# A change to a kernel

A Trainium2 kernel in raw Bass. Each change is traced through the code before it is run; then its result is given, and at the end why.

## The inputs

From the reference program:

~~~python
kernel_name = 'mk_xattn_ffn_d4_seqx_r8_a664a6'
~~~

The reference program's inputs, by name, type and shape:

~~~text
x: float32 [8, 128, 128]
ctx_1024: float32 [8, 128, 128]
mask_Bx1xSxS2_bk0: bool [8, 1, 128, 128]
L0_xattn_Wq: float32 [128, 128]
L0_xattn_Wk: float32 [128, 128]
L0_xattn_Wv: float32 [128, 128]
L0_xattn_Wo: float32 [128, 128]
L0_ffn_Ws: float32 [128, 8]
L0_ffn_bs: float32 [8]
L0_ffn_W1: float32 [8, 128, 512]
L0_ffn_b1: float32 [8, 512]
L0_ffn_W2: float32 [8, 512, 128]
L0_ffn_b2: float32 [8, 128]
L1_xattn_W_q: float32 [128, 128]
L1_xattn_W_k: float32 [128, 128]
L1_xattn_W_v: float32 [128, 128]
L1_xattn_W_proj: float32 [128, 128]
L1_xattn_b_proj: float32 [128]
L1_ffn_w_gate: float32 [384, 128]
L1_ffn_w_up: float32 [384, 128]
L1_ffn_w_down: float32 [128, 384]
L2_xattn_Wq: float32 [128, 128]
L2_xattn_bq: float32 [128]
L2_xattn_Wkv: float32 [128, 256]
L2_xattn_bkv: float32 [256]
L2_xattn_Wo: float32 [128, 128]
L2_xattn_bo: float32 [128]
L2_ffn_centroids: float32 [8, 128]
L2_ffn_ln_g: float32 [8, 128]
L2_ffn_ln_b: float32 [8, 128]
L2_ffn_W1: float32 [8, 128, 512]
L2_ffn_b1: float32 [8, 512]
L2_ffn_W2: float32 [8, 512, 128]
L2_ffn_b2: float32 [8, 128]
L3_xattn_Wq: float32 [16, 128, 8]
L3_xattn_bq: float32 [16, 8]
L3_xattn_Wk: float32 [16, 128, 8]
L3_xattn_bk: float32 [16, 8]
L3_xattn_Wv: float32 [16, 128, 8]
L3_xattn_bv: float32 [16, 8]
L3_xattn_Wo: float32 [128, 128]
L3_xattn_bo: float32 [128]
L3_ffn_routers: float32 [4, 128, 16]
L3_ffn_W1: float32 [16, 128, 512]
L3_ffn_W2: float32 [16, 512, 128]
~~~

## The kernel

This version passes the check below. Parts that the changes do not touch are left out, as marked.

~~~python
import concourse.bass as bass
from concourse import mybir
from contextlib import ExitStack
F32 = mybir.dt.float32
BF16 = mybir.dt.bfloat16
I32 = mybir.dt.int32
U32 = mybir.dt.uint32
U8 = mybir.dt.uint8
ALU = mybir.AluOpType
ACT = mybir.ActivationFunctionType
AX = mybir.AxisListType
P = 128
# ... lines 13 to 25 left out
SB = 32
# ... lines 27 to 29 left out
GD = B * P // SB // NS
NB = GD * NS
NG = GS + GD
NG8 = E8 * SB // P + GD
# ... lines 34 to 66 left out
        self.before, self.par = before, par
# ... lines 68 to 73 left out
M1 = Mix(2, "relu", E8, NG8, B, None, 5, 1, 1, 0)
MC = [Mix(3, "silu", E16, NG, B + NG8 + NG * i, None, 7, 2, 1 + i, 1 + i) for i in range(NT)]
TIE = -(2.0 ** -25)
def build(nc, a, out):
    ctx = ExitStack()
    with ctx:
        def sb(name, shape, dt=F32):
            return ctx.enter_context(nc.sbuf_tensor(name, shape, dt))
        sems = {}
        def S(name):
            if name not in sems:
                sems[name] = ctx.enter_context(nc.semaphore(name))
            return sems[name]
        def due(n):
            return not (isinstance(n, int) and n <= 0)
        x = sb("x", [P, B, D])
        xn = sb("xn", [P, B, D])
        xnT = sb("xnT", [P, B * P])
        ctxT = sb("ctxT", [P, B * P])
        KT = sb("KT", [P, 2, B, P])
        Va = sb("Va", [P, B, H, DH + 1])
        Qa = sb("Qa", [P, 2, P])
        Mp = sb("Mp", [P, H, ROWS])
        rs = sb("rs", [P, H])
        o_sb = sb("o_sb", [P, D])
        oT = sb("oT", [P, P])
        scr = sb("scr", [P, 3 * QC * B * P])
        PT = [scr[:, 0:2048].rearrange("p (c n) -> p c n", c=2), scr[:, 6144:8192].rearrange("p (c n) -> p c n", c=2)]
        QT = scr[:, 2048:4096].rearrange("p (c b q) -> p c b q", c=2, b=B)
        Km = scr[:, 4096:6144].rearrange("p (u c v k) -> p u c v k", u=KB, c=2, v=2)
        hot = scr[:, 4096:8192].bitcast(BF16).rearrange("p (e b s) -> p e b s", e=E8, b=B)
        probs = scr[:, 4096:5120].rearrange("p (b e k) -> p b e k", b=B, e=E8)
        prob1 = probs[:, :, :, 0]
        same = scr[:, 9152:9216].bitcast(BF16)
        above = scr[:, 8192:8704].bitcast(BF16)
        tv = scr[:, 8704:8704 + E8 * B * 5 // 2].bitcast(BF16).rearrange("p (e b n) -> p e b n", e=E8, b=B)
        prest = scr[:, 8896:8896 + B * E8].rearrange("p (e b) -> p e b", e=E8)
        ties = scr[:, 8960:8960 + 3 * B * E8].rearrange("p (n b e) -> p n b e", n=3, b=B)
        brow = scr[0:2 * 8, 4096:4096 + P].rearrange("p (h r) -> p h r", h=HC)
        craw = scr[:, 0:B * D].rearrange("p (b d) -> p b d", b=B)
        fill = sb("fill", [P, B, P], BF16)
        spareb = fill[:, 0:4, :].rearrange("p b k -> p (b k)")
        unmasked = sb("unmasked", [P, B], BF16)
        eps1 = sb("eps1", [P, B])
        mask8 = sb("mask8", [P, B, P], U8)
        wq = sb("wq", [P, 4, H, ROWS])
        wk = sb("wk", [P, 4, H, ROWS])
        wv = sb("wv", [P, 4, D])
        wo = sb("wo", [P, 4, D])
        bcol = sb("bcol", [P, 8, 2])
        bv = sb("bv", [P, 2, D])
        bo = sb("bo", [P, 3, D])
        ident = sb("ident", [P, P])
        identb = sb("identb", [P, P], BF16)
        tri = sb("tri", [P, P], BF16)
        ones = sb("ones", [P, P])
        onesb = sb("onesb", [P, P], BF16)
        hmask = sb("hmask", [P, HC])
        hmask4 = sb("hmask4", [P, HV])
        hmask2 = sb("hmask2", [P, 2])
        ind = sb("ind", [P, 2, 2, HC * P], BF16)
        half = sb("half", [P, B])
        spare = sb("spare", [P, 1])
        stats = sb("stats", [P, B, 6])
        mv = sb("mv", [P, B, 2])
        rstd = sb("rstd", [P, B])
        big = sb("big", [P, 4 * E8 * F])
        wraw = big[:, 2 * E8 * F:2 * E8 * F + 1280].rearrange("p (n d) -> p n d", n=10)
        wqr = big[:, 2 * E8 * F + 1280:2 * E8 * F + 2432].rearrange("p (n k) -> p n k", n=3)
        W1 = {0: big[:, 0:E8 * F], 2: big[:, 2 * E8 * F:3 * E8 * F], 3: big[:, 0:E16 * F]}
        W2 = {0: big[:, E8 * F:2 * E8 * F], 2: big[:, 3 * E8 * F:4 * E8 * F], 3: big[:, E16 * F:2 * E16 * F]}
        b1r = sb("b1r", [P, E8, F])
        b2r = sb("b2r", [P, E8, D])
        nb1 = sb("nb1", [P, FC + 1, E8])
        nbd = scr[:, 8320:8320 + GD * (FC + 1) * NS].rearrange("p (q c u) -> p q c u", q=GD, c=FC + 1)
        b28 = sb("b28", [E8, D])
        b2p = sb("b2p", [E8, D])
        lnT = sb("lnT", [P, 2, E8])
        b8 = sb("b8", [E8, F])
        e8w = sb("e8w", [E8, 3, D])
        rw = sb("rw", [P, 2, E8])
        rw16 = sb("rw16", [P, NT, E16])
        bs8 = sb("bs8", [P, E8])
        lg = sb("lg", [P, NG * E16])
        lt = sb("lt", [P, NG * E16])
        ohb = sb("ohb", [P, (NG + 1) * E16], BF16)
        r1 = sb("r1", [P, NG])
        wtop = sb("wtop", [P, NG])
        erev = sb("erev", [P, E16])
        c1 = sb("c1", [P, E16])
        blocks = sb("blocks", [P, E16 + 1])
        before = sb("before", [P, E16 + 1])
        own = sb("own", [P, P], BF16)
        slotf = sb("slotf", [P, NG])
# ... lines 168 to 173 stand in the diff
        rowi = sb("rowi", [P, NG], I32)
        groups = sb("groups", [P, NG], BF16)
        far = sb("far", [P, E16])
        blank = sb("blank", [P, 2, NG], BF16)
        jcmp = scr[0:1, 7040:7040 + NB * E16].rearrange("p (j e) -> p j e", j=NB)
        bef = sb("bef", [1, NB])
        be = sb("be", [1, NB], I32)
        lane = sb("lane", [P, NG], BF16)
        lanesx = sb("lanesx", [P, P, NG], BF16)
        keepT = lanesx[:, :, :].rearrange("p s b -> p (s b)")[:, 0:B * P].rearrange("p (b q) -> p b q", b=B)
        group = sb("group", [P, NG])
        tok2 = sb("tok2", [P, B, 2], BF16)
        w3 = sb("w3", [P, NG, 3], BF16)
        wrest = sb("wrest", [P, NG])
        tok = sb("tok", [P, NG], I32)
        wslot = sb("wslot", [P, NG])
        xs = sb("xs", [P, 2, D])
        xsT = sb("xsT", [P, 2, P])
        hb = sb("hb", [P, F])
        oU = hb
        hs = sb("hs", [P, F])
        hT = sb("hT", [P, F])
        ys = sb("ys", [P, 2, D])
        kv = sb("kv", [P, len(BITS)], I32)
        kvm = sb("kvm", [P, WHOLE])
        lowf = sb("lowf", [P, 2])
        tbits = sb("tbits", [P, 4], I32)
        low, base, delta, cand = (tbits[:, n:n + 1] for n in range(4))
        cnt = sb("cnt", [P, 1])
        enough = sb("enough", [P, 1], BF16)
        idx = sb("idx", [P, E8], I32)
        idxf = sb("idxf", [P, E8])
        rv = sb("rv", [P, E8])
        xn2 = scr[:, 2048:3072].rearrange("p (b d) -> p b d", b=B)
        toki = scr[:, 0:B * P].bitcast(I32)
        tokf = scr[:, 1024:1024 + B * P]
        oh = scr[:, 2048:4096].rearrange("p (a t) -> p a t", a=2)
        ohT = scr[0:E8, 1024:1024 + B * P]
        b1z = hT[:, 0:FC * E8 * (2 * E8 - 1)].rearrange("p (c e z) -> p c e z", c=FC, e=E8)
        lnz = hs[:, 0:E8 * (2 * E8 - 1)].rearrange("p (e z) -> p e z", e=E8)
        b1rows = hb[0:E8, :]
        KTf = KT[:, :, :, :].rearrange("p c b k -> p (c b k)")
        W1d = [KTf[:, 0:2 * F], KTf[:, 2 * F:4 * F], scr[:, 7296:7296 + 2 * F],
               b2r[:, :, :].rearrange("p e d -> p (e d)")]
        W1x = [KTf[:, 0:2 * F], KTf[:, 2 * F:4 * F], x[:, :, :].rearrange("p b d -> p (b d)"),
               b2r[:, :, :].rearrange("p e d -> p (e d)")]
        W2d = [b1r[:, 2 * n:2 * n + 2, :].rearrange("p u f -> p (u f)") for n in range(4)]
        xsg = scr[:, 0:1024].rearrange("p (a d) -> p a d", a=XG)
        ysg = scr[:, 1024:1024 + NG * D].rearrange("p (a d) -> p a d", a=NG)
        yt = scr[:, 3072:4096].rearrange("p (b d) -> p b d", b=B)
        lane1 = scr[:, 4096:4608].bitcast(BF16).rearrange("p (s b) -> p s b", b=B)
        hsg = scr[:, 4608:5632].rearrange("p (a f) -> p a f", a=2)
        hTg = scr[:, 5632:6656].rearrange("p (a f) -> p a f", a=2)
        group1 = scr[:, 6656:6656 + B * NG // 2].bitcast(BF16).rearrange("p (b g) -> p b g", b=B)
        tokg = scr[:, 6720:6720 + B * NG].bitcast(BF16).rearrange("p (b n g) -> p b n g", b=B, n=2)
        rows = scr[:, 0:NG * RW].rearrange("p (g c) -> p g c", g=NG)
        lanen = scr[:, 3120:3888].bitcast(BF16).rearrange("p (s b) -> p s b", b=NG)
        groupn = scr[:, 3888:3960].bitcast(BF16).rearrange("p (b g) -> p b g", b=NG)
        fromg = scr[:, 3960:4104].bitcast(BF16).rearrange("p (b n g) -> p b n g", b=NG, n=2)
        wg = scr[:, 4104:4320].bitcast(BF16).rearrange("p (b g n) -> p b g n", b=NG, n=3)
        offs = sb("offs", [P, 2, NG])
        zrow = sb("zrow", [P, 2, 2 * NG], BF16)
        padrow = sb("padrow", [P, RW])
        ids = sb("ids", [P, B, RW - 2 * D])
        padded = sb("padded", [P, NG])
        xn_d = nc.dram_tensor("xn_d", (B * P + P, D), F32, kind="Internal").ap()
        ya_d = nc.dram_tensor("ya_d", (B * P + NG * P, D), F32, kind="Internal").ap()
        yb_d = nc.dram_tensor("yb_d", (B * P + NG * P, D), F32, kind="Internal").ap()
        xr_d = nc.dram_tensor("xr_d", (B * P + P, RW), F32, kind="Internal").ap()
        y0_d = nc.dram_tensor("y0_d", (NG * P + P, RW), F32, kind="Internal").ap()
        y1_d = nc.dram_tensor("y1_d", (NG * P + P, RW), F32, kind="Internal").ap()
        rows_from = [xr_d, y0_d, y1_d, y0_d]
        rows_to = [y0_d, y1_d, y0_d]
        wqT = sb("wqT", [P, 3, QF])
        wqTf = wqT[:, :, :].rearrange("p n k -> p (n k)")
        ranked = wqTf[:, 0:NG * E16]
        erevn = wqTf[:, NG * E16:2 * NG * E16].rearrange("p (b e) -> p b e", b=NG)
        wsc = sb("wsc", [P, 36])
        wrc = sb("wrc", [P, 36])
        am = sb("am", [P, 7])
        qs = sb("qs", [P, 4, 2])
        qo = sb("qo", [P, 3, 2])
        QG, QU, QV = (scr[:, QC * B * P * n:QC * B * P * (n + 1)].rearrange("p (c t) -> p c t", c=QC) for n in range(3))
        PAIRS = [slice(2 * c, 2 * c + 2) for c in range(QC)]
        GU = [(0, 0, 0), (1, 2, 0), (2, 4, 0), (0, 1, 1), (1, 3, 1), (2, 5, 1)]
        magic, unmagic = wrc[:, 0:1], wrc[:, 1:2]
        psum = ctx.enter_context(nc.psum_tensor("psum", [P, 8, 512], F32))
        bank = [psum[:, n, :] for n in range(8)]
        Mpf = Mp[:, :, :].rearrange("p h r -> p (h r)")
        def turned(i):
            return bank[2 if i == B - 1 else 7]
        def outs(i):
            return bank[3 if i == B - 1 else 7]
        VB = {2: 0, 3: 1}
        OB = {1: 0, 2: 1, 3: 2}
        WU = 4
        def pair(u):
            return psum[:, u:u + 2, :].rearrange("p a n -> p (a n)")
        PAD = [("wq", 0, 0), ("wk", 0, 1), ("wq", 2, 2), ("wk", 2, 3), ("wq", 3, 4), ("wk", 3, 5)]
        def pool_rstd(pool, link, n, i):
            t = slice(PARTS[n][i].start, PARTS[n][i].stop)
            pool.wait_ge(S("var_ready"), part(n, i))
            if n == XL[1]:
                link(pool, pool.tensor_tensor(rstd[:, t], mv[:, t, 1], eps1[:, t], ALU.add))
            else:
                link(pool, pool.tensor_scalar(rstd[:, t], mv[:, t, 1], EPS, None, ALU.add))
# ... lines 280 to 290 stand in the diff
                        pool.wait_ge(S(f"weights_ps{c}"), n0 + i - KB + 1)
                    pool.tensor_tensor(Km[:, i % KB, c, :, :], KT[:, c, i, :].unsqueeze(1).to_broadcast([P, 2, P]),
                                       hmask2[:, :].unsqueeze(2).to_broadcast([P, 2, P]), ALU.mult
                                       ).then_inc(S(f"km_ready{c}"), 1)
        def act_xnT(act, m):
            for n in range(2):
                act.wait_ge(S("xnT_ps"), 2 * m + n + 1)
                act.activation(xnT[:, 512 * n:512 * n + 512], bank[n], ACT.Copy).then_inc(S("xnT_copied"), 1)
        def act_attention(act, L):
            n0 = B * L
            def copies(dst, src_sem, done, row, which):
                for n in which:
                    h, c = n // 2, n % 2
                    act.wait_ge(S(src_sem), 4 * L + n + 1)
                    act.activation(dst[:, c, 4 * h:4 * h + 4, :].rearrange("p b k -> p (b k)"), bank[4 + n],
                                   ACT.Identity, bias=bcol[:, row, c:c + 1]).then_inc(S(done), 1)
            def exp(i, c):
                act.wait_ge(S(f"weights_ps{c}"), n0 + i + 1)
                if i > 1:
                    act.wait_ge(S(f"av_ps{c}"), n0 + i - 1)
                act.activation(PT[i % 2][:, c, :], pair(WU), ACT.Exp, scale=SCALE
                               ).then_inc(S(f"exp{c}"), 1)
            def copy_oU(i):
                act.wait_ge(S("av_ps1"), n0 + i + 1)
                if i > 0:
                    act.wait_ge(S("avs_ps"), n0 + i)
                act.activation(oU[:, :], bank[6], ACT.Copy).then_inc(S("oU_copied"), 1)
            def copy_oT(i):
                act.wait_ge(S("oT_ps"), n0 + i + 1)
                act.activation(oT[:, :], outs(i)[:, 0:P], ACT.Copy).then_inc(S("oT_copied"), 1)
            copies(KT, "k_ps", "k_copied", 4 + L, range(4))
            for n in range(2):
                act.wait_ge(S("xnT_ps"), 2 * XT[L] + n + 1)
                act.activation(xnT[:, 512 * n:512 * n + 512], bank[6 * n], ACT.Copy).then_inc(S("xnT_copied"), 1)
                copies(QT, "q_ps", "q_copied", L, range(2 * n, 2 * n + 2))
            for i in range(B + 2):
                if 1 < i < B:
                    copy_oT(i - 2)
                if i < B:
                    exp(i, 0)
                if 0 < i <= B:
                    copy_oU(i - 1)
                if i >= B:
                    copy_oT(i - 2)
                if i < B:
                    exp(i, 1)
        def tile_stats(dve, tiles, src):
            for b in tiles:
                last = dve.bn_stats(stats[:, b, :], src[:, b, :])
            return last
        def part_variance(dve, link, n, i, last):
            link(dve, last)
            for b in PARTS[n][i]:
                last = dve.bn_aggr(mv[:, b, :], stats[:, b, :])
            last.then_inc(S("var_ready"), 1)
        def normalise_tiles(dve, n, i, src, dst, tiles):
            dve.wait_ge(S("rstd_ready"), part(n, i))
            for b in tiles:
                dve.tensor_scalar(dst[:, b, :], src[:, b, :], mv[:, b, 0:1], rstd[:, b:b + 1],
                                  ALU.subtract, ALU.mult).then_inc(S("xn_ready"), 1)
        def sum_and_normalise(dve, link, n, add):
            for i, tiles in enumerate(HALVES):
                add(i)
                part_variance(dve, link, n, i, tile_stats(dve, tiles, x))
            for i, tiles in enumerate(HALVES):
                normalise_tiles(dve, n, i, x, xn, tiles)
        def dve_values(dve, L):
            if L > 0:
                dve.wait_ge(S("ld_bo"), 16 * 5)
            for n in range(2):
                dve.wait_ge(S("v_ps"), 2 * L + n + 1)
                src = bank[2 + n].rearrange("p (b h d) -> p b h d", b=4, h=H)
                dst = Va[:, 4 * n:4 * n + 4, :, 0:DH]
                if L in VB:
                    for b in range(4):
                        last = dve.tensor_tensor(dst[:, b], src[:, b],
                                                 bv[:, VB[L], :].rearrange("p (h d) -> p h d", h=H), ALU.add)
                else:
                    last = dve.tensor_copy(dst, src)
            last.then_inc(S("v_copied"), 1)
# ... lines 371 to 475 left out
        def pe_attention(pe, L):
# ... lines 477 to 619 left out
            if L == 0:
                pe.wait_ge(S("consts"), 1)
# ... lines 622 to 671 left out
        def pe_blocks(pe, m, pick):
# ... lines 673 to 679 left out
            def hidden(j, p):
                e = expert(pe, m, j)
                pe.wait_ge(S("xsT_copied"), n0 + j + 1)
                pe.matmul(bank[1], xsT[:, p, :], w1[:, bass.ds(e * F, F)], start=True, stop=True
# ... lines 684 to 697 left out
            def outputs(j, p):
# ... lines 699 to 702 left out
                for c in range(FC):
                    ins = pe.matmul(bank[3][:, 0:D], hT[:, P * c:P * c + P], w2[:, bass.ds(e * F + P * c, D)],
# ... lines 705 to 731 left out
        def dve_blocks(dve, link, m, hots, chosen):
# ... lines 733 to 743 left out
            def hidden(j):
                e = expert(dve, m, j)
                dve.wait_ge(S("h_ps"), n0 + j + 1)
                bias = b1r[:, bass.ds(e, 1), :].rearrange("p a f -> p (a f)")
# ... lines 748 to 750 left out
            def outputs(j, p):
# ... lines 752 to 757 left out
                dve.tensor_scalar(oh[:, p, :], tokf, idxf[:, bass.ds(j, 1)], rv[:, bass.ds(j, 1)],
# ... lines 759 to 857 left out
        def dve_choice(dve, link):
            dve_softmax(dve, link, M0, E8, bs8[:, :]).then_inc(S("probs"), 1)
            for r, bit in enumerate(BITS):
                dve.tensor_scalar(kv[:, r:r + 1], iotp[:, :], ROWS - 1 if r + 1 < len(BITS) else 3, bit,
# ... lines 862 to 939 left out
        def pool_choice(pool, link):
            def gather(j):
# ... lines 942 to 944 left out
                pool.indirect_dma_start(xs[:, p, :], None, xn_d[:, :], bass.IndirectOffsetOnAxis(idx[:, j:j + 1], 0)
# ... lines 946 to 1168 left out
                        ins = pe.matmul(y, b1z[:, c, e, E8 - 1 - e:2 * E8 - 1 - e], W2[2][:, F * e + P * c:F * e + P * c + D],
                                        start=False, stop=e == E8 - 1 and c == FC - 1, skip_group_check=True)
                    if e == E8 - 1:
                        ins.then_inc(S("b2_folded_ps"), 1)
            def product(which, n):
                c, k, h = GU[n]
                pe.matmul(bank[k], wqT[:, which, P * c:P * c + P], xnT[:, 512 * h:512 * h + 512], start=True, stop=True
                          ).then_inc(S("gu_ps"), 1)
            pe.wait_ge(S("ld_e2"), 16 * (1 + FC))
            pe.wait_ge(S("ld_b2"), 32)
            pe.wait_ge(S("oU_copied"), 2 * B)
            pe_xnT(pe, 3, "xn_ready", 3 * B)
            pe_scale(pe, 0)
            unread_beside(pe, 12)
            pe.wait_ge(S("late_copied"), 5)
            for n in range(6):
                if n % 3 == 0:
                    pe.wait_ge(S("xnT_copied"), 7 + n // 3)
                product(0, n)
            pe_scale(pe, 1)
            unread_beside(pe, 14)
            for c in range(QC):
                if c < 2:
                    pe.wait_ge(S("gate_taken"), c + 1)
                else:
                    pe.wait_ge(S("gate2_taken"), 1)
                product(1, c)
                product(1, c + 3)
            pe_scale(pe, 2)
            fold_b1_rows()
            pe.wait_ge(S("up_taken"), QC)
            unread(pe, 5, 4)
            turn_b1()
            unread(pe, 5, 6)
            pe_scale(pe, 3)
            fold_b2(range(E8))
            unread(pe, 5, 5)
            pe_scale(pe, 4)
            unread(pe, 5, 6)
            for c in range(QC):
                if c < 2:
                    pe.wait_ge(S("o_whole"), c + 1)
                else:
                    pe.wait_ge(S("act_scaled"), 3)
                for b in range(B):
                    ins = pe.matmul(bank[b // 4][:, P * (b % 4):P * (b % 4) + P], QV[:, c, P * b:P * b + P],
                                    wqT[:, 2, P * c:P * c + P], start=c == 0 and b % 4 == 0, stop=c == QC - 1,
                                    skip_group_check=True)
                    if c == QC - 1 and b % 4 == 3:
                        ins.then_inc(S("down_ps"), 1)
        LAY = [M1] + MC
        group_experts = {}
        def order(li):
            return ORDER if li >= 0 else ORDER8
        def chain_group(li, g):
            return LAY[li + 1].before + g
        def static(li, g):
            return order(li)[g] < GS
        def at(li, d):
            return order(li).index(GS + d)
        def staged(li, d):
            return 2 * GD * (li + 1) + d + 1
        def rows_in(li, g):
            n = g // XG + 1
            if li >= 0:
                n += (NG - g % XG + XG - 1) // XG * li + (NG8 - g % XG + XG - 1) // XG
            return 16 * n
        def staged_experts(engine, li, d):
            if d % 2 == 0:
                _, group_experts[engine] = nc.values_load_multi_w_load_instructions(
                    be[0:1, 2 * d:2 * d + NS], engines=[engine], min_val=0, max_val=LAY[li + 1].E - 1,
                    skip_runtime_bounds_check_because="a count of at most E experts, clamped to E - 1 when written")
            return group_experts[engine][2 * (d % 2):2 * (d % 2) + 2]
        def weights(w, ring, li, g, u):
            q = order(li)[g]
            if q < GS:
                return w[LAY[li + 1].layer][:, F * (NS * q + u):F * (NS * q + u) + F]
            return ring[(2 * (q - GS) + u // 2) % len(ring)][:, F * (u % 2):F * (u % 2) + F]
        def logits_due(li, part):
            return 3 if li == 0 else 2 * li + 2 + part
        def lanes_due(li, b):
            return 1 if li < 0 else 2 * li + 2 + b // (OLD[li] // 2)
        def sp_combined(sp):
            sp.wait_ge(S("rows_out"), 16 * NG8)
            for h in range(2):
                sp.dma_start(yt[:, 4 * h:4 * h + 4, :],
                             yb_d[512 * h:512 * h + 512, :].rearrange("(b p) d -> p b d", p=P)
                             ).then_inc(S(f"yt_ld{h}"), 16)
        def sp_rows(sp, li):
            for g in range(NG):
                sp.wait_ge(S("y_ready"), chain_group(li, g) + 1)
                sp.dma_start(rows_to[li][P * g:P * g + P, :], rows[:, g, :]).then_inc(S("rows_stored"), 16)
        def act_stage(act, li, d):
            k = LAY[li + 1]
            if d == 0:
                act.wait_ge(S("block_experts"), k.route + 1)
            if d >= len(W2d):
                act.wait_ge(S("y_ps"), chain_group(li, at(li, (d - len(W2d)) // 2)) + 1)
            for u, e in enumerate(staged_experts(mybir.EngineType.Activation, li, d)):
                ins = act.activation(W2d[d % len(W2d)][:, F * u:F * u + F], W2[k.layer][:, bass.ds(e * F, F)], ACT.Copy)
            ins.then_inc(S("w2_staged"), 1)
        def act_steps(act, li, hidden, outputs):
            nb = LAY[li + 1].nb
            ready = [max(at(li, d // 2) - 2, at(li, (d - len(W2d)) // 2) + 2 if d >= len(W2d) else 0) for d in range(2 * GD)]
            act_stage(act, li, 0)
            act_stage(act, li, 1)
            for t in range(nb + 2):
                if t < nb:
                    hidden(t)
                if t > 1 and outputs is not None:
                    outputs(t - 2)
                for d in range(2, 2 * GD):
                    if ready[d] == t:
                        act_stage(act, li, d)
        def act_routed(act):
            act_xnT(act, M1.xt)
            for n in range(2):
                act.wait_ge(S("ohT_ps"), n + 1)
                act.activation(ohT[:, 512 * n:512 * n + 512], bank[6 + n][0:E8, :], ACT.Copy).then_inc(S("ohT_copied"), 1)
            for n, dst in enumerate((hs, hT)):
                act.wait_ge(S("bias_ps"), n + 1)
                act.activation(dst[:, :], bank[6 + n], ACT.Copy).then_inc(S("bias_copied"), 1)
            act.wait_ge(S("ld_e2"), 16 * (1 + FC))
            def hidden(g):
                n = chain_group(-1, g)
                act.wait_ge(S("h_ps"), n + 1)
                if g > 1:
                    act.wait_ge(S("hT_ps"), n - 1)
                act.activation(hsg[:, g % 2, :], bank[1 + g % 2], ACT.Copy).then_inc(S("h_ready"), 1)
            def outputs(g):
                act.wait_ge(S("y_ps"), chain_group(-1, g) + 1)
                act.activation(ysg[:, g, :], bank[[5, 7][g % 2]][:, 0:D], ACT.Copy).then_inc(S("y_ready"), 1)
            act_steps(act, -1, hidden, outputs)
        def act_layer(act, li):
            k = LAY[li + 1]
            nt = OLD[li]
            if li == 0:
                act_xnT(act, k.xt)
            act.wait_ge(S("logits_shifted"), k.exps + 1)
            act.activation(lt[:, 0:nt * E16], lg[:, 0:nt * E16], ACT.Exp).then_inc(S("logits_exp"), 1)
            act.activation(spare[:, :], half[:, 0:1], ACT.Silu)
            if li == 0:
                act.wait_ge(S("ld_e3"), 16 * (1 + FC))
            def hidden(g):
                n = chain_group(li, g)
                act.wait_ge(S("h_ps"), n + 1)
                if g > 1:
                    act.wait_ge(S("hT_ps"), n - 1)
                act.activation(hsg[:, g % 2, :], bank[1 + g % 2], ACT.Silu).then_inc(S("h_ready"), 1)
            def outputs(g):
                act.wait_ge(S("y_ps"), chain_group(li, g) + 1)
                if g == 0:
                    act.wait_ge(S("wslot_ready"), li + 1)
                act.activation(rows[:, g, 0:D], bank[[5, 7][g % 2]][:, 0:D], ACT.Copy,
                               scale=wslot[:, ORDER[g]:ORDER[g] + 1]).then_inc(S("y_ready"), 1)
            act_steps(act, li, hidden, outputs if li < NT - 1 else None)
        def pool_routed(pool):
            k = M1
            pool.wait_ge(S("group1_ready"), k.route + 1)
            pool.tensor_tensor(tokg[:, :, :, :], group1[:, :, :].unsqueeze(2).to_broadcast([P, B, 2, NG]),
                               tok2[:, :, :].unsqueeze(3).to_broadcast([P, B, 2, NG]), ALU.mult
                               ).then_inc(S("tokg_ready"), 1)
            pool.wait_ge(S("rowi_ready"), k.route + 1)
            pool.wait_ge(S("xn_stored"), 32)
            def gather(g):
                q = ORDER8[g]
                if g >= XG:
                    pool.wait_ge(S("xsT_ps"), chain_group(-1, g - XG) + 1)
                pool.indirect_dma_start(xsg[:, g % XG, :], None, xn_d[0:B * P + P, :],
                                        bass.IndirectOffsetOnAxis(rowi[:, q:q + 1], 0)
                                        ).then_inc(S(f"rows_in{g % XG}"), 16)
            def scatter(g):
                q = ORDER8[g]
                pool.wait_ge(S("y_ready"), chain_group(-1, g) + 1)
                pool.indirect_dma_start(yb_d[:, :], bass.IndirectOffsetOnAxis(tok[:, q:q + 1], 0),
                                        ysg[:, g, :], None).then_inc(S("rows_out"), 16)
# ... lines 1345 to 1358 left out
        def pool_layer(pool, link, li):
# ... lines 1360 to 1370 left out
            def gather(g):
# ... lines 1372 to 1374 left out
                pool.indirect_dma_start(rows[:, g, :], None, rows_from[li][:, :],
                                        bass.IndirectOffsetOnAxis(rowi[:, q:q + 1], 0)
# ... lines 1377 to 1394 left out
            for g in range(NG):
                pool.wait_ge(S("y_ready"), chain_group(li, g) + 1)
                pool.indirect_dma_start(tokens_out, bass.IndirectOffsetOnAxis(tok[:, g:g + 1], 0),
                                        rows[:, g, 0:D], None, bounds_check=B * P - 1, oob_is_err=False
                                        ).then_inc(S("rows_out"), 16)
# ... lines 1400 to 1422 left out
        def dve_stage(dve, li, d):
# ... lines 1424 to 1430 left out
            for u, e in enumerate(staged_experts(mybir.EngineType.DVE, li, d)):
                if li < 0:
                    dve.tensor_copy(nbd[:, d // 2, :, 2 * (d % 2) + u:2 * (d % 2) + u + 1], nb1[:, :, bass.ds(e, 1)])
                ins = dve.tensor_copy((W1d if li < 0 else W1x)[d % len(W1d)][:, F * u:F * u + F], W1[k.layer][:, bass.ds(e * F, F)])
# ... lines 1435 to 1777 left out
            sp.dma_start(W1[L].rearrange("p (e f) -> p e f", e=E8), a[k + "W1"].rearrange("e d f -> d e f")
                         ).then_inc(S(f"ld_e{L}"), 16)
            for c in range(FC):
                sp.dma_start(W2[L].rearrange("p (e c d) -> p e c d", e=E8, c=FC)[:, :, c, :],
                             a[k + "W2"][:, P * c:P * c + P, :].rearrange("e p d -> p e d")
                             ).then_inc(S(f"ld_e{L}"), 16)
        @block.sync
        def _(sp):
            row = lambda ap: ap.rearrange("(a n) -> a n", a=1)
            hdk = lambda ap: ap.rearrange("h d k -> d h k")
            hc = lambda ap: ap.rearrange("(c h d) -> c h d", c=2, d=DH)
            sp.dma_start(craw, a["ctx_1024"].rearrange("b p d -> p b d")).then_inc(S("ld_ctx"), 16)
            sp.wait_ge(S("brow_clear"), 1)
            for n, ap in ((2, hc(a["L2_xattn_bq"])), (6, hc(a["L2_xattn_bkv"][0:D])),
                          (3, a["L3_xattn_bq"].rearrange("(c h) d -> c h d", c=2)),
                          (7, a["L3_xattn_bk"].rearrange("(c h) d -> c h d", c=2))):
                sp.dma_start(brow[2 * n:2 * n + 2, :, 0:DH], ap).then_inc(S("ld_brow"), 16)
            sp.dma_start(wv[:, 0, :], a["L0_xattn_Wv"]).then_inc(S("ld_wv0"), 16)
            sp.dma_start(wo[:, 0, :], a["L0_xattn_Wo"]).then_inc(S("ld_wv0"), 16)
            for n, k in enumerate(["w_gate", "w_up"]):
                sp.dma_start(wqr[:, n, :].rearrange("p (t i) -> p t i", t=QC),
                             a["L1_ffn_" + k].rearrange("(t p) i -> p t i", p=P)).then_inc(S("ld_wqr"), 16)
            sp.dma_start(wqr[:, 2, :], a["L1_ffn_w_down"]).then_inc(S("ld_wqr"), 16)
            sp.dma_start(mask8[:, :, :], a["mask_Bx1xSxS2_bk0"].rearrange("b a q k -> q (a b) k")
                         ).then_inc(S("ld_mask"), 16)
            k = "L0_ffn_"
            sp.dma_start(rw[:, 0, :], a[k + "Ws"]).then_inc(S("ld_b0"), 16)
            sp.dma_start(bs8[:, :], row(a[k + "bs"]).to_broadcast([P, E8])).then_inc(S("ld_b0"), 16)
            for n, k in enumerate(["W_q", "W_k", "W_v", "W_proj"]):
                sp.dma_start(wraw[:, 6 + n, :], a["L1_xattn_" + k]).then_inc(S("ld_wt"), 16)
            for n, k in enumerate(["ln_g", "ln_b", "centroids"]):
                sp.dma_start(e8w[:, n, :], a["L2_ffn_" + k]).then_inc(S("ld_e8w"), 16)
            sp.dma_start(wraw[:, 2, :], a["L2_xattn_Wq"]).then_inc(S("ld_w"), 16)
            sp.dma_start(wraw[:, 3, :], a["L2_xattn_Wkv"][:, 0:D]).then_inc(S("ld_w"), 16)
            for n, k in ((4, "L3_xattn_Wq"), (5, "L3_xattn_Wk")):
                sp.dma_start(wraw[:, n, :].rearrange("p (h k) -> p h k", h=H), hdk(a[k])).then_inc(S("ld_w"), 16)
            sp.dma_start(wv[:, 2, :], a["L2_xattn_Wkv"][:, D:2 * D]).then_inc(S("ld_wv"), 16)
            sp.dma_start(wv[:, 3, :].rearrange("p (h k) -> p h k", h=H), hdk(a["L3_xattn_Wv"])).then_inc(S("ld_wv"), 16)
            sp.dma_start(wo[:, 2, :], a["L2_xattn_Wo"]).then_inc(S("ld_wv"), 16)
            sp.dma_start(wo[:, 3, :], a["L3_xattn_Wo"]).then_inc(S("ld_wv"), 16)
            sp.dma_start(bv[:, 0, :], row(a["L2_xattn_bkv"][D:2 * D]).to_broadcast([P, D])).then_inc(S("ld_bo"), 16)
            sp.dma_start(bv[:, 1, :], a["L3_xattn_bv"].rearrange("h (a d) -> a (h d)", a=1).to_broadcast([P, D])
                         ).then_inc(S("ld_bo"), 16)
            for n, k in enumerate(["L1_xattn_b_proj", "L2_xattn_bo", "L3_xattn_bo"]):
                sp.dma_start(bo[:, n, :], row(a[k]).to_broadcast([P, D])).then_inc(S("ld_bo"), 16)
            sp.dma_start(b8[:, :], a["L2_ffn_b1"]).then_inc(S("ld_b2"), 16)
            sp.dma_start(rw16[:, :, :], a["L3_ffn_routers"].rearrange("n d e -> d n e")).then_inc(S("ld_rw16"), 16)
            load_experts(sp, 0)
            k = "L0_ffn_"
            sp.dma_start(b1r[:, :, :].rearrange("p e f -> p (e f)"),
                         a[k + "b1"].rearrange("e (a f) -> a (e f)", a=1).to_broadcast([P, E8 * F])
                         ).then_inc(S("ld_b0"), 16)
            sp.dma_start(b2r[:, :, :].rearrange("p e d -> p (e d)"),
                         a[k + "b2"].rearrange("e (a d) -> a (e d)", a=1).to_broadcast([P, E8 * D])
                         ).then_inc(S("ld_b0"), 16)
            sp.dma_start(b28[:, :], a["L2_ffn_b2"]).then_inc(S("ld_b2"), 16)
            sp.wait_ge(S("zero"), 1)
            sp.dma_start(xn_d[B * P:B * P + P, :], hT[:, 0:D]).then_inc(S("spare_cleared"), 16)
            sp.wait_ge(S("consts"), 2)
            for t, n in ((xr_d, B), (y0_d, NG), (y1_d, NG)):
                sp.dma_start(t[n * P:n * P + P, :], padrow[:, :]).then_inc(S("spare_cleared"), 16)
            with nc.allow_non_contiguous_dma(reason="the numbers beside each row"):
                sp.dma_start(xr_d[0:B * P, 2 * D:RW].rearrange("(b p) c -> p b c", p=P), ids[:, :, :]).then_inc(S("spare_cleared"), 16)
            sp.wait_ge(S("xn_ready"), 2 * B)
            sp.dma_start(xn_d[0:B * P, :].rearrange("(b p) d -> p b d", p=P), xn[:, :, :]).then_inc(S("xn_stored"), 16)
            sp.wait_ge(S("w_pad"), len(PAD))
            sp.wait_ge(S("late_ps"), 5)
            load_experts(sp, 2)
            sp.wait_ge(S("y_ready"), M0.nb)
            sp.dma_start(W1[3].rearrange("p (e f) -> p e f", e=E16), a["L3_ffn_W1"].rearrange("e d f -> d e f")
                         ).then_inc(S("ld_e3"), 16)
            sp.wait_ge(S("xn_ready"), 7 * B)
            sp.dma_start(xn_d[0:B * P, :].rearrange("(b p) d -> p b d", p=P), xn2).then_inc(S("xn_stored"), 16)
            sp_combined(sp)
            for c in range(FC):
                sp.dma_start(W2[3].rearrange("p (e c d) -> p e c d", e=E16, c=FC)[:, :, c, :],
                             a["L3_ffn_W2"][:, P * c:P * c + P, :].rearrange("e p d -> p e d")).then_inc(S("ld_e3"), 16)
            sp.wait_ge(S("xn_ready"), 9 * B)
            for n, t in enumerate((xn, x)):
                sp.dma_start(xr_d[0:B * P, D * n:D * n + D].rearrange("(b p) d -> p b d", p=P), t[:, :, :]
                             ).then_inc(S("xn_stored"), 16)
# ... lines 1859 to 1864 stand in the diff
            def pad(entries):
                for name, layer, n in entries:
                    dst = (wq if name == "wq" else wk)[:, layer, :, 0:DH]
                    pool.tensor_copy(dst, wraw[:, n, :].rearrange("p (h d) -> p h d", h=H)).then_inc(S("w_pad"), 1)
            pool.memset(brow[:, :, :], 0.0).then_inc(S("brow_clear"), 1)
            link(pool, pool.memset(ident[:, :], 0.0))
            pool.affine_select(out=ident[:, :], in_=ident[:, :], compare_op=ALU.not_equal, fill=1.0,
                               base=0, pattern=[[-1, P]], channel_multiplier=1).then_inc(S("ident_ready"), 1)
            pool.wait_ge(S("brow_clear"), 1)
            link(pool, pool.memset(brow[:, :, DH:DH + 1], 1.0))
            pool.memset(brow[0:8, :, DH:DH + 1], 0.0).then_inc(S("brow_clear"), 1)
            pool.memset(wq[:, :, :, :], 0.0)
            pool.memset(half[:, :], -0.5)
            link(pool, pool.memset(wk[:, :, :, :], 0.0))
            pool.wait_ge(S("ld_w0"), 32)
            pad(PAD[0:2])
            pool.memset(tri[:, :], 1.0)
            pool.memset(hmask[:, :], 1.0)
            pool.memset(Va[:, :, :, DH:DH + 1], 1.0)
            link(pool, pool.memset(Mp[:, :, :], 0.0))
            pool_rstd(pool, link, XL[0], 0)
            link(pool, pool.affine_select(out=hmask[:, :], in_=hmask[:, :], compare_op=ALU.is_ge, fill=0.0, base=0,
                                          pattern=[[-ROWS, HC]], channel_multiplier=1))
            link(pool, pool.affine_select(out=hmask[:, :], in_=hmask[:, :], compare_op=ALU.is_ge, fill=0.0,
                                          base=ROWS - 1, pattern=[[ROWS, HC]], channel_multiplier=-1))
            link(pool, pool.tensor_tensor(hmask4[:, :], hmask[:, 0:HV], hmask[:, HV:HC], ALU.add))
            pool.tensor_tensor(hmask2[:, :], hmask4[:, 0:2], hmask4[:, 2:4], ALU.add)
            pool.wait_ge(S("ident_ready"), 1)
            pool.tensor_copy(identb[:, :], ident[:, :]).then_inc(S("consts"), 1)
            pool.memset(ones[:, :], 1.0)
            pool.memset(onesb[:, :], 1.0)
            pool.memset(hT[:, :], 0.0).then_inc(S("zero"), 1)
            pool.iota(iot[:, :], [[1, P]], 0, 0)
            pool.iota(iotp[:, :], [[0, 1]], 0, 1)
            link(pool, pool.affine_select(out=tri[:, :], in_=tri[:, :], compare_op=ALU.is_gt, fill=0.0, base=0,
                                          pattern=[[1, P]], channel_multiplier=-1))
            pool.tensor_scalar(erev[:, :], iot[:, 0:E16], -1.0, float(E16), ALU.mult, ALU.add)
            pool.tensor_copy(lanes[:, :], iot[:, :])
            pool.tensor_scalar(groups[:, :], iot[:, 0:NG], OWN / P - GS, None, ALU.add)
            pool.tensor_scalar(far[:, :], iot[:, 0:E16], -float(SB), float(SB * (E16 - 1)), ALU.mult, ALU.add)
            pool.tensor_copy(row[:, :], iotp[:, :])
            pool.tensor_scalar(blank[:, 0, :], iot[:, 0:NG], float(P), float(B * P), ALU.mult, ALU.add)
            pool.tensor_copy(blank[:, 1, :], iotp[:, 0:1].to_broadcast([P, NG]))
            pool.tensor_scalar(jrow[:, :], iot[0:1, 0:NB], float(SB), None, ALU.mult)
            pool.memset(blocks[:, 0:1], 0.0)
            pool.tensor_scalar(own[:, :], identb[:, :], OWN, None, ALU.mult)
            pool.memset(ohb[:, :], 0.0)
            pool.memset(padrow[:, 0:2 * D], 0.0)
            pool.memset(padrow[:, 2 * D:RW], float(PAD_ID))
            for n, spare_rows in enumerate((B * P, NG * P)):
                pool.tensor_scalar(offs[:, n, :], iot[:, 0:NG], float(P), -float(spare_rows), ALU.mult, ALU.add)
                pool.memset(zrow[:, n, 0:NG], float(spare_rows))
                pool.memset(zrow[:, n, NG:2 * NG], 0.0)
            link(pool, pool.tensor_scalar(tiles[:, :], iot[:, 0:B], float(P), None, ALU.mult))
            link(pool, pool.tensor_scalar(ids[:, :, :], tiles[:, :].unsqueeze(2).to_broadcast([P, B, RW - 2 * D]), row[:, 0:1], None,
                                          ALU.add))
            pool.tensor_scalar(tiles[:, :], iot[:, 0:B], float(P), OWN - P * (B + GS), ALU.mult, ALU.add
                               ).then_inc(S("consts"), 1)
            for L in range(4):
                first = 1 if L == 3 else 0
                pool_attention(pool, L, range(first))
                if L > 0:
                    for i in range(2):
                        pool_rstd(pool, link, XL[L], i)
                    pool.wait_ge(S("xn_ready"), XR[L] + B)
                pool_attention(pool, L, range(first, B))
                if L == 0:
                    pool.wait_ge(S("ld_mask"), 16)
                    pool.tensor_scalar(fill[:, :, :], mask8[:, :, :], 1.0, -FILL, ALU.subtract, ALU.mult
                                       ).then_inc(S("fill_ready"), 1)
                for i in range(2):
                    pool_rstd(pool, link, XL[L] + 1, i)
                if L == 0:
                    pool.wait_ge(S("ld_w"), 16 * (len(PAD) - 2))
                    pad(PAD[2:])
                    pool_choice(pool, link)
                if L == 1:
                    pool_quantised(pool)
                if L == 2:
                    pool_rstd(pool, link, 6, 0)
# ... lines 1945 to 2049 left out
~~~

## The check

Each version is built for the chip and then run in the instruction-level simulator with its race detector on. The run must end, and the outputs must be finite and agree with the reference within bounds. A version can fail by a data race, a semaphore race, a deadlock, NaN or inf, wrong values, a read of memory that it has not written, or a refusal by the build. The simulator fills memory that was never written with NaN and refuses most reads of bytes that still belong to an earlier tile.

## Change 1, to the kernel above

~~~diff
--- before.py
+++ after.py
@@ -168,6 +168,7 @@
         jrow = sb("jrow", [1, NB])
         iot = scr[:, 8448:8448 + P].bitcast(I32)
         iotp = sb("iotp", [P, 1], I32)
+        aside = sb("aside", [P, 3, 12])
         lanes = sb("lanes", [P, P], BF16)
         row = sb("row", [P, 1])
         tiles = sb("tiles", [P, B])
@@ -280,11 +281,17 @@
             pool.tensor_tensor(rstd[:, t], rstd[:, t], half[:, t], ALU.pow).then_inc(S("rstd_ready"), 1)
         def pool_attention(pool, L, tiles):
             n0 = B * L
+            if L == 1:
+                pool.wait_ge(S("consts"), 2)
             for i in tiles:
                 if i == KB and L in OB:
                     pool.wait_ge(S("ld_bo"), 16 * 5)
                     pool.tensor_tensor(x[:, :, :], x[:, :, :], bo[:, OB[L], :].unsqueeze(1).to_broadcast([P, B, D]), ALU.add
                                        ).then_inc(S("x_biased"), 1)
+                if L > 0:
+                    for n in range(3 * i // 2, 3 * (i + 1) // 2):
+                        pool.indirect_dma_start(aside[:, L - 1, n:n + 1], None, a["x"].rearrange("b p (d o) -> (b p d) o", o=1),
+                                                bass.IndirectOffsetOnAxis(iotp[:, 0:1], 0)).then_inc(S("aside_in"), 16)
                 for c in range(2):
                     pool.wait_ge(S("k_copied"), 4 * L + 2 * (i // 4) + c + 1)
                     if i >= KB:
@@ -1859,6 +1866,7 @@
             for li in range(NT - 1):
                 sp_rows(sp, li)
             sp.wait_ge(S("rows_out"), 16 * (NG8 + NG))
+            sp.wait_ge(S("aside_in"), 16 * 36)
         @block.gpsimd
         def _(pool):
             link = Link(S("pool_step"))
~~~

### Trace

1. Hunks in order.
 - Hunk 1 allocates `aside`, [P, 3, 12] F32, which is 144 bytes per partition.
 - Hunk 2a adds a Pool wait `consts` >= 2 when L == 1.
 - Hunk 2b adds, for L > 0, one or two Pool indirect DMAs per tile. Each goes from a flat view of input `x` into `aside[:, L - 1, n:n + 1]`, indexed by `iotp[:, 0:1]`, and raises the new semaphore `aside_in` by 16.
 - Hunk 3 adds a final SP wait for 16 * 36.

2. Space: 144 bytes are small beside `big` or `scr`. Constants behind NG and several shapes sit in omitted lines, so no exact total can be formed; nothing printed points to the limit.

3. Do the DMAs number 36?
 - The range is `3 * i // 2` to `3 * (i + 1) // 2`. For i=0 it is 0..1, so n=0. For i=1 it is 1..3, so n=1,2. For i=2, n=3. For i=3, n=4,5. For i=7 it is 10..12, so n=10,11.
 - Eight tiles (B = 8 fits the two 4-tile halves of `k_copied`) give columns 0..11 once each.
 - L=1 and L=2 call `range(0)`, then `range(0, 8)`. L=3 calls `range(1)`, then `range(1, 8)`, so tile 0 is issued once there too.
 - Three layers of 12 make 36, and 36 * 16 = 576, the awaited value. No count is short, so the SP wait can be met.

4. Could the wait on `aside_in` be met by the wrong increments? Many of these DMAs can be in flight together on one semaphore, and the Trainium skill's DMA page warns that a partial count does not say which transfer landed. The only wait is for 576, which is every increment there is, so no subset reaches it. Nothing clears the semaphore in the printed lines.

5. Can the `consts` wait hang Pool on itself?
 - Pool raises `consts` first at `pool.tensor_copy(identb...)` and again at the last `tiles` instruction.
 - Both come before `for L in range(4)`, with no wait on later work between them. SP already waits for 2 as well.
 - At L=1 the value is already due, and the repeated wait from the second call is harmless.

6. Is `iotp` written before descriptor generation reads it?
 - `pool.iota(iotp[:, :], [[0, 1]], 0, 1)` precedes the `tiles` instruction that makes `consts` 2. Each Q7 core works through its instructions in FIFO order, and completion needs all eight cores, so the second increment implies the iota is complete on every core.
 - L=2 and L=3 follow on the same queue behind that wait.
 - `iotp` is a separate allocation, unlike `iot`, which lies in `scr` and is reused. The printed later uses (`dve_choice`) only read it. Omitted lines could touch it, but nothing printed writes it again.

7. Source and bounds: the partition number selects a row of one F32 element, so indices 0..127 address the first 128 elements of `x`, well within B*P*D. The declaration of `x` is omitted; the flattening needs a contiguous three-dimensional input, the form in which `ctx_1024` is loaded. `x` is an input, and no printed line stores to it, so there is no DRAM writer to order against.

8. Destination: each DMA writes its own column of 4 bytes per partition. No two overlap, and no instruction reads `aside`, so there is no unwritten read and no write-after-read. Element alignment holds at 4 bytes. Overlapping flights on 16 engines are harmless without shared bytes.

9. Operand legality: indirect DMA is issued from GpSimd, SBUF is the target, no cast is visible, and the index is an I32 [P, 1]. This is the form of `gather`, with a row one element wide. Is one element refused as non-contiguous? The destination slice has unit step, and the source's last dimension has length 1. The Trainium skill gives sub-512-byte transfers a cost, not a prohibition. A builder restriction on such width is not visible, so a small doubt remains.

10. Neighbours on Pool: the DMA sits after the `x_biased` add and before the `k_copied` waits. It waits for nothing and touches neither `Km`, `x` nor `rstd`. `Link` ordering concerns `pool_step`, which is not raised here. About 128 small descriptor pairs per DMA, spread over three layers, delay later Pool work but add no cyclic wait. Existing semaphores keep their counts.

11. Weighing: the riskiest access is the descriptor read of `iotp`, closed by `pool.wait_ge(S("consts"), 2)`; the end is covered by the 576 wait. The residue is a build rule on one-element rows or unseen declarations. The outputs never use `aside`, so the values should be unchanged. The forecast is a pass.

Verdict before the run: it passes the check (chance of passing: 88 in 100).

### Result

The version passed the check. It also gave the right result on a Trainium2 chip.

## Why change 1 passed

A near version failed with a semaphore race:

~~~text
SemaphoreRace: SP (I-117) waits for semaphore $125 rows_out >= 544, which can be met by Pool (I-393) (incremented it to 16), Pool (I-400) (incremented it to 32), Pool (I-403) (incremented it to 48), Pool (I-410) (incremented it to 64), Pool (I-417) (incremented it to 80), Pool (I-420) (incremented it to 96), Pool (I-429) (incremented it to 112), Pool (I-438) (incremented it to 128), Pool (I-441) (incremented it to 144), Pool (I-450) (incremented it to 160), Pool (I-459) (incremented it to 176), Pool (I-462) (incremented it to 192), Pool (I-503) (incremented it to 208), Pool (I-510) (incremented it to 224), Pool (I-513) (incremented it to 240), Pool (I-520) (incremented it to 256), Pool (I-52 [cut]
~~~

From that version to this one:

~~~diff
--- before.py
+++ after.py
@@ -292,5 +292,5 @@
                     for n in range(3 * i // 2, 3 * (i + 1) // 2):
                         pool.indirect_dma_start(aside[:, L - 1, n:n + 1], None, a["x"].rearrange("b p (d o) -> (b p d) o", o=1),
-                                                bass.IndirectOffsetOnAxis(iotp[:, 0:1], 0)).then_inc(S("rows_out"), 16)
+                                                bass.IndirectOffsetOnAxis(iotp[:, 0:1], 0)).then_inc(S("aside_in"), 16)
                 for c in range(2):
                     pool.wait_ge(S("k_copied"), 4 * L + 2 * (i // 4) + c + 1)
@@ -1257,5 +1257,5 @@
             return 1 if li < 0 else 2 * li + 2 + b // (OLD[li] // 2)
         def sp_combined(sp):
-            sp.wait_ge(S("rows_out"), 16 * (NG8 + 24))
+            sp.wait_ge(S("rows_out"), 16 * NG8)
             for h in range(2):
                 sp.dma_start(yt[:, 4 * h:4 * h + 4, :],
@@ -1866,5 +1866,6 @@
             for li in range(NT - 1):
                 sp_rows(sp, li)
-            sp.wait_ge(S("rows_out"), 16 * (NG8 + NG + 36))
+            sp.wait_ge(S("rows_out"), 16 * (NG8 + NG))
+            sp.wait_ge(S("aside_in"), 16 * 36)
         @block.gpsimd
         def _(pool):
~~~

The risky spot is the completion count of the 36 added DMAs. Here each raises its own `S("aside_in")`, and the only wait on it asks for `16 * 36` = 576, the total of all its increments. No subset can meet that wait. `rows_out` keeps only its own scatters, so `sp.wait_ge(S("rows_out"), 16 * NG8)` needs no count of the added DMAs.

The near version put the added DMAs on `rows_out`. Its message names a wait of 544. That is `16 * (NG8 + 24)` with NG8 = 10; the final wait would need `NG8 + NG + 36` = 34, which is impossible. So the flagged wait is the one in `sp_combined`. It wants 24 added DMAs and 10 scatters, but the 12 of L == 3 raise the same semaphore. Tile 0's one DMA is issued ahead of that layer's `pool_rstd` and `xn_ready` waits, and no printed line makes it await the landing of the earlier DMAs; the other eleven stand behind those waits. Likely at least that one can fill the count before a scatter into `yb_d` lands; the message is cut before it would list it.

The rule stands in the message, a wait that different increments can meet, and the Trainium skill's DMA page warns likewise against two DMAs in flight on one semaphore. The index read is closed by `pool.wait_ge(S("consts"), 2)`, after the iota. The chip run of this version was right; the near version's chip run is not shown.

The trace in hindsight. The forecast was right. Step 4 decided it: the sole wait on `aside_in` equals every increment, which step 3 counts as 3 * 12 = 36, or 576. Step 4 does not set out the alternative, sharing `rows_out`, which is the fault the near version shows. The pass settles the doubts of steps 7 and 9: the build accepts the flattened source and the one-element rows. Step 6 allowed for omitted lines that could write `iotp`, and step 7 for the omitted declaration of `x`. Step 2 could form no space total, and the build now shows that the 144 bytes fit.

To carry over. When added DMAs signal a semaphore, check whether every wait on it counts all increments except those ordered after the wait or after the increments it counts; a total that mixes streams can be met by a later stream that is ordered after neither, in place of the one needed.
